# A change to a kernel

A Trainium2 kernel in raw Bass. Each change is traced through the code before it is run; then its result is given, and at the end why.

## The inputs

From the reference program:

~~~python
kernel_name = 'mk_pixart_seq_d4_seqx_r4_32abc5'
~~~

The reference program's inputs, by name, type and shape:

~~~text
x: float32 [16, 256, 256]
cond_1024: float32 [16, 256]
ctx_1024: float32 [16, 77, 256]
mask_BxS2_bf1: bool [16, 77]
mask_SxS_bk0: bool [256, 256]
L0_xcond_adaLN_W: float32 [256, 2304]
L0_xcond_adaLN_b: float32 [2304]
L0_xcond_norm1_w: float32 [256]
L0_xcond_qkv_W: float32 [256, 768]
L0_xcond_attn_out_W: float32 [256, 256]
L0_xcond_normc_w: float32 [256]
L0_xcond_cq_W: float32 [256, 256]
L0_xcond_ck_W: float32 [256, 256]
L0_xcond_cv_W: float32 [256, 256]
L0_xcond_co_W: float32 [256, 256]
L0_xcond_norm2_w: float32 [256]
L0_xcond_mlp_W1: float32 [256, 1024]
L0_xcond_mlp_b1: float32 [1024]
L0_xcond_mlp_W2: float32 [1024, 256]
L0_xcond_mlp_b2: float32 [256]
L1_xcond_Wq: float32 [256, 256]
L1_xcond_bq: float32 [256]
L1_xcond_Wkv: float32 [256, 512]
L1_xcond_bkv: float32 [512]
L1_xcond_Wp: float32 [256, 256]
L1_xcond_bp: float32 [256]
L1_xcond_Wss_q: float32 [256, 512]
L1_xcond_bss_q: float32 [512]
L1_xcond_Wss_kv: float32 [256, 512]
L1_xcond_bss_kv: float32 [512]
L2_xcond_W_mod: float32 [256, 1536]
L2_xcond_b_mod: float32 [1536]
L2_xcond_W_qkv: float32 [256, 768]
L2_xcond_b_qkv: float32 [768]
L2_xcond_W_proj: float32 [256, 256]
L2_xcond_b_proj: float32 [256]
L2_xcond_W_qc: float32 [256, 256]
L2_xcond_b_qc: float32 [256]
L2_xcond_W_kvc: float32 [256, 512]
L2_xcond_b_kvc: float32 [512]
L2_xcond_W_cproj: float32 [256, 256]
L2_xcond_b_cproj: float32 [256]
L2_xcond_W_mlp1: float32 [256, 1024]
L2_xcond_b_mlp1: float32 [1024]
L2_xcond_W_mlp2: float32 [1024, 256]
L2_xcond_b_mlp2: float32 [256]
L3_xcond_ln1_w: float32 [512, 256]
L3_xcond_ln1_b: float32 [512]
L3_xcond_ln2_w: float32 [512, 256]
L3_xcond_ln2_b: float32 [512]
L3_xcond_ln3_w: float32 [512, 256]
L3_xcond_ln3_b: float32 [512]
L3_xcond_qkv_w: float32 [768, 256]
L3_xcond_sa_out_w: float32 [256, 256]
L3_xcond_q_w: float32 [256, 256]
L3_xcond_k_w: float32 [256, 256]
L3_xcond_v_w: float32 [256, 256]
L3_xcond_ca_out_w: float32 [256, 256]
L3_xcond_ffn_w1: float32 [1024, 256]
L3_xcond_ffn_b1: float32 [1024]
L3_xcond_ffn_w2: float32 [256, 1024]
L3_xcond_ffn_b2: float32 [256]
~~~

## The kernel

This version passes the check below. Parts that the changes do not touch are left out, as marked.

~~~python
from contextlib import ExitStack
import concourse.bass as bass
from concourse import mybir
F32 = mybir.dt.float32
F32R = mybir.dt.float32r
BF16 = mybir.dt.bfloat16
U8 = mybir.dt.uint8
ALU = mybir.AluOpType
ACT = mybir.ActivationFunctionType
AX_X = mybir.AxisListType.X
P = 128
B, S, D = 16, 256, 256
H, HD = 16, 16
CTX = 77
CTXP = CTX + 1
FF = 4 * D
TC = S // P
FC = D // P
FFC = FF // P
PAIRS = H // 2
SCALE = HD ** -0.5
MASKED = 2.0 ** 120
VW = 32
VC = HD + 1
HG = P // VW
NG = H // HG
HALVES = 2
PER_HALF = NG // HALVES
SLOTS = 6
# ... lines 30 to 35 left out
QUERIES = 4
# ... lines 37 to 75 stand in the diff
HOP = {"pe": 0.29, "act": 0.21, "dve": 0.14, "pool": 0.12, "sp": 0.1}
TABLE = 1.28
ISSUE = {"ldw": 2.5, "zq": 0.63, "lh": 1.26, "ll": 0.63, "sd": 0.63}
TILES = {"S": "rows", "ST": "rows", "W": "columns"}
# ... lines 80 to 82 left out
    whole, mask, context = blk.whole, 1 if blk.mask else 0, not blk.whole and j == 1
# ... lines 84 to 114 left out
    def __init__(self, job, k, blk, name, j, eng, after, fill):
        self.job, self.li, self.seq, self.slot = job, job // B, job % B, job % SLOTS
        self.k, self.blk, self.name, self.j, self.eng, self.fill = k, blk, name, j, eng, fill
        self.after = [a for a in after if a is not None]
        self.before, self.cost = [], cost(blk, name, j)
        self.takes, self.gives = rings_of(blk, name, j)
        self.buf = self.n = None
        self.prior, self.got, self.times = {}, {}, {}
def rings_of(blk, name, j):
    takes, gives = (), ()
# ... lines 125 to 152 left out
    if name == "ldx":
        takes += ("x_in",)
# ... lines 155 to 160 stand in the diff
    if name == "W" and j == NG - 1:
        gives += ("own",) if blk.whole else ("cross",)
    if name == "pv":
        takes, gives = takes + ("back",), gives + ("gen",)
# ... lines 165 to 173 left out
class Program:
    def __init__(self):
        self.step, self.steps, self.ends, self.weights = {}, [], {}, {}
        for job in range(len(LAYERS) * B):
            self.job_steps(job)
        for st in self.steps:
            for a in st.after:
                a.before.append(st)
        for st in reversed(self.steps):
            st.rank = st.cost + HOP[st.eng] + max([b.rank for b in st.before if b.job == st.job], default=0.0)
        self.run()
    def add(self, job, k, blk, name, j, eng, after, fill=None):
        st = Step(job, k, blk, name, j, eng, after, fill)
        self.step[job, k, name, j] = st
# ... lines 188 to 208 stand in the diff
            ln = add("ln", 0, "dve", [last, left])
            nx = add("nx", 0, "dve", [add("rs", 0, "pool", [ln])])
            xT = add("xT", 0, "pe", [nx])
            xe = add("xe", 0, "act", [xT], xT)
            xb = add("xb", 0, "pool", [nx, ready, gate, None if k else kept]) if blk.out_bias else None
# ... lines 214 to 226 stand in the diff
            up = add("up", j, "pe", [xe, ready])
            ups.append(add("ge", j, "act", [up], up))
        for c in range(TC):
# ... lines 230 to 236 stand in the diff
            low = add("lo", j, "dve", [high], None if blk.rope else fill)
            none = add("zq", j, "sp", [xe]) if j == 0 else None
            return [add("lh", j, "sp", [add("ph", j, "act", [high]), none]), add("ll", j, "sp", [add("pw", j, "sp", [low]), none])]
        if blk.whole:
            qkv = add("qkv", 0, "pe", [xe, ready])
            queries = high_and_low(0, qkv)
            qkv = add("qkv", 1, "pe", [xe, ready, qkv])
            keys = high_and_low(1, qkv)
# ... lines 245 to 260 stand in the diff
        for u in range(blk.uses):
            rows = add("S", u, "pe", queries + keys)
# ... lines 263 to 280 left out
        for h in range(HALVES if blk.whole else 1):
            atT = add("atT", h, "pe", divided[h:h + 1] if blk.whole else divided)
            joined.append(add("ae", h, "act", [atT], atT))
        out = add("out", 0, "pe", joined)
# ... lines 285 to 295 stand in the diff
        table, now, events, left = None, 0.0, [], len(self.steps)
        for st in self.steps:
# ... lines 298 to 312 left out
            was, self.tiles = self.tiles, TILES.get(st.name, "whole")
# ... lines 314 to 324 left out
        while left:
            started = False
            for eng in ENGINES:
                if busy[eng] > now + 1e-9:
                    continue
# ... lines 330 to 336 stand in the diff
                if st.name in loads:
                    loads[st.name] += 1
# ... lines 339 to 384 left out
            for b in st.before:
                missing[b] -= 1
                if not missing[b]:
                    could[b.eng].append(b)
        self.length = now
        for order in self.order.values():
            seen = {}
            for st in order:
                for key in ((st.name, st.slot, st.j), (st.name, st.slot), st.name, (st.name, "rope", st.blk.rope),
                            (st.name, st.slot, "way", st.j, st.blk.whole or st.j == 0)):
                    seen[key] = seen.get(key, 0) + 1
                st.nth_part, st.nth, st.nth_all = seen[st.name, st.slot, st.j], seen[st.name, st.slot], seen[st.name]
                st.nth_rope = seen[st.name, "rope", st.blk.rope]
                st.nth_way = seen[st.name, st.slot, "way", st.j, st.blk.whole or st.j == 0]
def chunks_of(blk, h):
    return [h] if blk.whole else list(range(FC))
def column(n):
    return n % (PAIRS // FC) * FC + n // (PAIRS // FC)
def dit_stack(nc, a):
    plan = Program()
    step = plan.step
    keep = ExitStack()
    with keep:
        def sb(name, shape, dt=F32, stack=keep):
            return stack.enter_context(nc.sbuf_tensor(name, shape, dt))
        def sem(name):
            return keep.enter_context(nc.semaphore(name))
        def per_slot(name, shape, dt=F32):
            return [sb(f"{name}{s}", shape, dt) for s in range(SLOTS)]
# ... lines 414 to 416 left out
        gen = [keep.enter_context(nc.psum_tensor(f"gen{b}", [P, 512], F32)) for b in range(GEN)]
# ... lines 418 to 422 left out
        b_qk = sb("b_qk", [P, 6, FC])
        mod_all = sb("mod_all", [P, B, N_MOD * 2 * FC])
        maskq = sb("maskq", [P, 2, TC * S], BF16)
        maskk = sb("maskk", [P, 2, TC * S], BF16)
# ... lines 427 to 429 left out
        x_dram = nc.dram_tensor("x_scratch", (B, S, D), F32, kind="Internal").ap()
        parts_dram = nc.dram_tensor("parts_scratch", (SLOTS, 3, P, 2, FC * S), F32, kind="Internal").ap()
# ... lines 432 to 453 left out
        adaln_loaded = {key: sem(f"adaln_loaded_{key}") for key in ("L0", "L1q", "L1kv", "L2", "L3a", "L3b", "L3c")}
# ... lines 455 to 467 left out
        with ExitStack() as pro:
# ... lines 469 to 471 left out
            ada = {"L0": sb("ada0", [P, FC, 9 * D], F32, pro), "L1q": sb("ada1q", [P, FC, 2 * D], F32, pro),
                   "L1kv": sb("ada1kv", [P, FC, 2 * D], F32, pro), "L2": sb("ada2", [P, FC, 6 * D], F32, pro),
                   "L3a": sb("ada3a", [P, FC, 2 * D], F32, pro), "L3b": sb("ada3b", [P, FC, 2 * D], F32, pro),
                   "L3c": sb("ada3c", [P, FC, 2 * D], F32, pro)}
# ... lines 476 to 479 left out
            gates = sb("gates", [B, N_GATE * D], F32, pro)
# ... lines 481 to 507 left out
            with nc.Block() as block:
# ... lines 509 to 591 left out
                def _(pe):
# ... lines 593 to 611 left out
                    for g, (key, col, silu) in enumerate(gate_src):
                        c = siluT if silu else condT
                        out = banks[g // 2][0:B, g % 2 * D:g % 2 * D + D]
                        for kc in range(FC):
                            pe.matmul(out, c[:, kc, :], ada[key][:, kc, col:col + D], start=kc == 0, stop=False)
# ... lines 617 to 626 stand in the diff
        gate = [sb(f"gate{i}", [P, D]) for i in range(GATES)]
        xhat = per_slot("xhat", [P, TC, D])
# ... lines 629 to 639 stand in the diff
        rstd = per_slot("rstd", [P, TC])
        c_stats = per_slot("c_stats", [CTX, 6])
        c_mean_var = per_slot("c_mean_var", [CTX, 2])
        c_var_eps = per_slot("c_var_eps", [CTX, 1])
# ... lines 644 to 646 left out
        turned = [sb(f"turned{i}", [P, FC * S]) for i in range(TURNED)]
# ... lines 648 to 670 stand in the diff
        x_stored = slot_sems("x_stored")
        var_ready, rstd_ready, xhat_ready = (sem(n) for n in ("var_ready", "rstd_ready", "xhat_ready"))
        c_var_ready, c_rstd_ready, chat_ready = (sem(n) for n in ("c_var_ready", "c_rstd_ready", "chat_ready"))
        max_turned, hi_done, lo_done = (sem(n) for n in ("max_turned", "hi_done", "lo_done"))
        high_stored, low_stored, parts_placed = ([slot_sems(f"{n}{way}_") for way in range(3)]
# ... lines 676 to 679 left out
        rotated = sem("rotated")
        gen_full = [sem(f"gen_full{b}") for b in range(GEN)]
        gen_moved = [sem(f"gen_moved{b}") for b in range(GEN)]
        score_full = [sem(f"score_full{b}") for b in range(SCORES)]
        max_done = [sem(f"max_done{b}") for b in range(SCORES)]
# ... lines 685 to 707 stand in the diff
            return gen_full[fill.buf], fill.nf + 1
        def moved(fill):
            return gen_moved[fill.buf], fill.n + 1
        def score_filled(fill):
            return score_full[fill.buf], fill.nf + 1
# ... lines 713 to 719 stand in the diff
        def stored(job):
            st = plan.ends[job, "stx"]
# ... lines 722 to 728 left out
        def gate_of(st):
            return of(st, "ldg").got["gates"]
        def queries_of(st):
# ... lines 732 to 737 stand in the diff
            return rows_ready[st.j][st.slot], 16 * st.nth_part
        def width(st):
            return FC * CTXP if way(st) == 2 else FC * S
        def wait_parts(eng, st):
            eng.wait_ge(*stored_high(of(st, "ph", st.j)))
            eng.wait_ge(*stored_low(of(st, "pw", st.j)))
        def way(st):
            return st.j if st.blk.whole or st.j == 0 else 2
# ... lines 746 to 751 left out
        def stored_low(pw):
            return low_stored[way(pw)][pw.slot], 16 * pw.nth_way
# ... lines 754 to 760 stand in the diff
            return key_columns(t) if way(st) == 2 else t[:, :].rearrange("p (c k) -> p c k", c=FC)
        with nc.Block() as block:
            @block.sync
            def _(sp):
                def load_x(st):
# ... lines 766 to 771 left out
                    if st.li:
                        sp.wait_ge(*stored(st.job - B))
                    src = x_dram if st.li else a["x"]
                    sp.dma_start(x_in[buf][:, :, :], src[st.seq].rearrange("(c p) d -> p c d", p=P)).then_inc(x_loaded[buf], 16)
                def load_context(st):
# ... lines 777 to 785 stand in the diff
                    sp.dma_start(gate[buf][:, :], src).then_inc(gate_loaded[buf], 16)
                def store_low(st):
                    n = width(st)
                    sp.wait_ge(*lo_finished(of(st, "lo", st.j)))
                    sp.dma_start(parts_dram[st.slot, way(st), :, 1, 0:n], parts_of(st).bitcast(F32)[:, 1, 0:n]).then_inc(low_stored[way(st)][st.slot], 16)
                def rows_of(st):
                    stack = (lambda: queries_of(st), lambda: k_self[own(st)], lambda: k_cross[cross_of(st)])[way(st)]()
# ... lines 793 to 822 left out
                def store_x(st):
                    s = st.slot
                    sp.wait_ge(*moved(ends_in(st.job)))
                    dst = a["out"] if st.li == len(LAYERS) - 1 else x_dram
                    sp.dma_start(dst[st.seq].rearrange("(c p) d -> p c d", p=P), x[s][:, :, :]).then_inc(x_stored[s], 16)
                def load_weights(st):
# ... lines 829 to 836 stand in the diff
                    elif st.name == "ldc":
# ... lines 838 to 854 left out
                for s in range(SLOTS):
                    sp.wait_ge(x_stored[s], 16 * len(range(s, len(LAYERS) * B, SLOTS)))
            @block.tensor
            def _(pe):
# ... lines 859 to 867 stand in the diff
# ... lines 868 to 876 left out
                def project(out, xT, weight, cols):
                    for fc in range(FC):
                        mm = pe.matmul(out, xT[:, fc], weight[:, fc, cols], start=fc == 0, stop=fc == FC - 1)
                    return mm
# ... lines 881 to 888 left out
                def transpose_context(st):
# ... lines 890 to 897 left out
                    mm.then_inc(gen_full[st.buf], 1)
                def project_in(st):
                    s, blk, j = st.slot, st.blk, st.j
                    context = not blk.whole and j > 0
                    pe.wait_ge(*moved(of(st, "cT" if context else "xT")))
# ... lines 903 to 919 stand in the diff
                        for t in range(2):
                            rows, first = slice(64 * t, 64 * t + 64), 64 - 64 * half
# ... lines 922 to 1000 left out
                def transpose_output(st):
# ... lines 1002 to 1009 left out
                    mm.then_inc(gen_full[st.buf], 1)
                def project_out(st):
                    s, blk = st.slot, st.blk
                    for h in range(HALVES if blk.whole else 1):
# ... lines 1014 to 1020 stand in the diff
                    pe.wait_ge(*moved(of(st, "xT")))
                    wait_weights(st)
                    buf = fill(st)
# ... lines 1024 to 1030 stand in the diff
                    for j in range(FFC // 2):
# ... lines 1032 to 1038 stand in the diff
                        transpose_tokens(st)
# ... lines 1040 to 1060 left out
            def _(act):
# ... lines 1062 to 1070 left out
                        act.wait_ge(weighed, before.nth_all)
                def store_high(st):
                    n = width(st)
                    act.wait_ge(hi_done, of(st, "hi", st.j).nth_all)
# ... lines 1075 to 1081 stand in the diff
                for st in plan.order["act"]:
                    s, blk, j = st.slot, st.blk, st.j
                    if st.name == "xe":
# ... lines 1085 to 1088 left out
                        else:
                            ins = act.copy(xnT[s][:, :, :], buf[:, :].rearrange("p (f t) -> p f t", f=FC))
                        ins.then_inc(gen_moved[st.fill.buf], 1)
                    elif st.name == "ce":
# ... lines 1093 to 1101 stand in the diff
                        if blk.whole:
# ... lines 1103 to 1134 left out
                    elif st.name == "pv":
# ... lines 1136 to 1139 left out
                        act.copy(oT[st.buf][:, :, :], pv).then_inc(gen_moved[st.fill.buf], 1)
                    elif st.name == "ae":
                        act.wait_ge(*filled(st.fill))
                        chunks = chunks_of(blk, j)
# ... lines 1144 to 1152 stand in the diff
                        fn = ACT.Gelu_apprx_tanh if blk.gelu == "tanh" else ACT.Gelu
                        for i in range(2):
                            ins = act.activation(hT[:, 2 * j + i, :], gen[st.fill.buf][:, i * S:i * S + S], fn, bias=b1[:, 2 * j + i:2 * j + i + 1])
                        ins.then_inc(gen_moved[st.fill.buf], 1)
            @block.gpsimd
            def _(pool):
                n_gated, read = 0, None
                for st in plan.order["pool"]:
                    s, blk = st.slot, st.blk
                    if st.name == "rs":
                        pool.wait_ge(var_ready, of(st, "ln").nth_all)
                        pool.tensor_tensor(rstd[s][:, :], var_eps[s][:, :], minus_half[:, :], ALU.pow).then_inc(rstd_ready, 1)
                    elif st.name == "crs":
                        pool.wait_ge(c_var_ready, of(st, "cl").nth_all)
                        pool.tensor_tensor(c_rstd[s][:, :], c_var_eps[s][:, :], minus_half[0:CTX, 0:1], ALU.pow).then_inc(c_rstd_ready, 1)
                    elif st.name == "xb":
# ... lines 1169 to 1176 stand in the diff
                                pool.wait_ge(biased, read.nth_all)
                            n_gated, read = n_gated + 1, st
                            pool.tensor_tensor(gated_bias[:, :], add[:, :], gate[gate_of(st)][:, :], ALU.mult).then_inc(gated, 1)
# ... lines 1180 to 1183 left out
            def _(dve):
# ... lines 1185 to 1189 left out
                def statistics(st):
# ... lines 1191 to 1195 left out
                    for c in range(TC):
                        ins = dve.bn_stats(stats[s][:, c, :], src[:, c, :])
                    link(ins)
                    dve.memset(pause[:, :], 0.0)
# ... lines 1200 to 1206 stand in the diff
                    for c in range(TC):
                        ins = dve.tensor_scalar(xhat[s][:, c, :], src[:, c, :], mean_var[s][:, c, 0:1], rstd[s][:, c:c + 1],
                                                ALU.subtract, ALU.mult)
                    ins.then_inc(xhat_ready, 1)
                def context_statistics(st):
                    s, ctx = st.slot, of(st, "ldc")
                    dve.wait_ge(*loaded_context(ctx))
# ... lines 1214 to 1220 stand in the diff
                    dve.tensor_scalar(ctx[:, :], ctx[:, :], c_mean_var[s][:, 0:1], c_rstd[s][:, 0:1],
                                      ALU.subtract, ALU.mult).then_inc(chat_ready, 1)
                def turn(st):
# ... lines 1224 to 1236 left out
                    link(dve.tensor_tensor(other, other, table(st, sinT), ALU.mult))
# ... lines 1238 to 1248 stand in the diff
                    dve.wait_ge(hi_done, of(st, "hi", j).nth_all)
                    if st.blk.rope:
                        value = by_chunk(st, turned[of(st, "rt", j).got["turned"]])
                        dve.tensor_tensor(low, value, high, ALU.subtract).then_inc(lo_done, 1)
# ... lines 1253 to 1255 left out
                    if st.blk.qkv_bias:
                        for c in range(FC):
                            ins = dve.scalar_tensor_tensor(out=low[:, c, :], in0=bank[:, c, :], scalar=qk_bias_of(st)[:, c:c + 1],
                                                           in1=high[:, c, :], op0=ALU.add, op1=ALU.subtract)
                    else:
# ... lines 1261 to 1273 stand in the diff
                            dve.wait_ge(weighed, before.nth_all)
                        dve.tensor_tensor(v_cross[cross_of(st)][:, :, 0:HD], src, vb, ALU.add).then_inc(gen_moved[st.fill.buf], 1)
                        return
# ... lines 1277 to 1283 stand in the diff
                    ins.then_inc(gen_moved[st.fill.buf], 1)
# ... lines 1285 to 1369 left out
    def get(name):
        return np.ascontiguousarray(inputs[name])
# ... lines 1372 to 1389 left out
    mask = np.asarray(inputs["mask_SxS_bk0"])
# ... lines 1391 to 1423 left out
~~~

## The check

Each version is built for the chip and then run in the instruction-level simulator with its race detector on. The run must end, and the outputs must be finite and agree with the reference within bounds. A version can fail by a data race, a semaphore race, a deadlock, NaN or inf, wrong values, a read of memory that it has not written, or a refusal by the build. The simulator fills memory that was never written with NaN and refuses most reads of bytes that still belong to an earlier tile.

## Change 1, to the kernel above

~~~diff
--- before.py
+++ after.py
@@ -37,39 +37,33 @@
 CROSS = 3
 GATES = 2
 OWN = 2
-MAXIMA = 3
+MAXIMA = 2
 X_IN = 2
 CTX_IN = 2
+CTX_T = 2
 class Block:
-    def __init__(self, kind, mod=None, rope=False, mask=False, gate=None, qkv_bias=False, out_bias=False,
-                 ctx=None, ctx_mod=None, gelu=None):
-        self.kind, self.mod, self.rope, self.mask, self.gate = kind, mod, rope, mask, gate
-        self.qkv_bias, self.out_bias, self.ctx, self.ctx_mod, self.gelu = qkv_bias, out_bias, ctx, ctx_mod, gelu
+    def __init__(self, of, kind, area, eps, mod=None, rope=None, mask=False, gate=None, qk_bias=None, out_bias=False,
+                 ctx=None, ctx_mod=None, gelu=None, behind=None):
+        self.of, self.kind, self.area, self.eps, self.behind = of, kind, area, eps, behind
+        self.mod, self.rope, self.mask, self.gate = mod, rope, mask, gate
+        self.qk_bias, self.out_bias, self.ctx, self.ctx_mod, self.gelu = qk_bias, out_bias, ctx, ctx_mod, gelu
+        self.qkv_bias = qk_bias is not None
         self.whole = kind == "self"
         self.uses = PAIRS if self.whole else PAIRS // 2
         self.per_group = 2 if self.whole else 1
-class Layer:
-    def __init__(self, name, eps, rope_period, mod0, mods, gate0, gates, blocks):
-        self.name, self.eps, self.rope_period, self.blocks = name, eps, rope_period, blocks
-        self.mod0, self.mods, self.gate0, self.gates = mod0, mods, gate0, gates
-        self.kinds = [b.kind for b in blocks]
 LAYERS = [
-    Layer("L0", 1e-5, P, 0, 3, 0, 3, [
-        Block("self", mod=0, rope=True, mask=True, gate=0),
-        Block("cross", mod=1, gate=1, mask=True, ctx="raw"),
-        Block("mlp", mod=2, gate=2, out_bias=True, gelu="tanh")]),
-    Layer("L1", 1e-5, None, 3, 2, None, 0, [
-        Block("cross", mod=0, qkv_bias=True, out_bias=True, ctx="norm", ctx_mod=1)]),
-    Layer("L2", 1e-6, None, 5, 2, 3, 2, [
-        Block("self", mod=0, qkv_bias=True, out_bias=True, gate=0),
-        Block("cross", qkv_bias=True, out_bias=True, ctx="norm"),
-        Block("mlp", mod=1, gate=1, out_bias=True, gelu="tanh")]),
-    Layer("L3", 1e-5, S, 7, 3, None, 0, [
-        Block("self", mod=0, rope=True),
-        Block("cross", mod=1, rope=True, ctx="raw"),
-        Block("mlp", mod=2, out_bias=True, gelu="erf")]),
+    [Block("L0", "self", "A", 1e-5, mod=0, rope=P, mask=True, gate=0),
+     Block("L0", "cross", "B", 1e-5, mod=1, gate=1, mask=True, ctx="raw"),
+     Block("L0", "mlp", "M", 1e-5, mod=2, gate=2, out_bias=True, gelu="tanh")],
+    [Block("L1", "cross", "C", 1e-5, mod=3, qk_bias=0, out_bias=True, ctx="norm", ctx_mod=4, behind=(0, 0)),
+     Block("L2", "self", "A", 1e-6, mod=5, qk_bias=2, out_bias=True, gate=3),
+     Block("L2", "cross", "B", 1e-6, qk_bias=4, out_bias=True, ctx="norm"),
+     Block("L2", "mlp", "M", 1e-6, mod=6, gate=4, out_bias=True, gelu="tanh")],
+    [Block("L3", "self", "C", 1e-5, mod=7, rope=S),
+     Block("L3", "cross", "A", 1e-5, mod=8, rope=S, ctx="raw"),
+     Block("L3", "mlp", "M", 1e-5, mod=9, out_bias=True, gelu="erf")],
 ]
-KINDS = ["self", "cross", "mlp"]
+AREAS = ["A", "B", "C", "M"]
 N_MOD = 10
 N_GATE = 5
 ENGINES = ("pe", "act", "dve", "pool", "sp")
@@ -155,6 +149,10 @@
     if name == "ldc":
         takes += ("ctx_in",)
     if name == "cT":
+        takes += ("ctxT",)
+    if name == "qkv" and j == 2 and not blk.whole:
+        gives += ("ctxT",)
+    if name == "cT":
         gives += ("ctx_in",)
     if name == "W" and j % PER_HALF == 0:
         takes += ("gen",)
@@ -188,21 +186,22 @@
         self.steps.append(st)
         return st
     def load_weights(self, li):
-        for k, blk in enumerate(LAYERS[li].blocks):
-            before = [i for i in range(li) if blk.kind in LAYERS[i].kinds]
-            users = [self.ends[before[-1] * B + seq, blk.kind] for seq in range(B)] if before else []
-            self.weights[li, blk.kind] = self.add(li * B, k, blk, "ldw", 0, "sp", users)
+        for k, blk in enumerate(LAYERS[li]):
+            before = blk.behind or max(((i, n) for i in range(li + 1) for n in range(len(LAYERS[i]))
+                                        if (i, n) < (li, k) and LAYERS[i][n].area == blk.area), default=None)
+            users = [self.ends[before[0] * B + seq, before[1]] for seq in range(B)] if before else []
+            self.weights[li, k] = self.add(li * B, k, blk, "ldw", 0, "sp", users)
     def job_steps(self, job):
         li, seq = job // B, job % B
-        layer, first = LAYERS[li], LAYERS[li].blocks[0]
+        layer, first = LAYERS[li], LAYERS[li][0]
         if seq == 0:
             self.load_weights(li)
         left = self.ends.get((job - SLOTS, "job"))
         kept = self.ends.get((job - SLOTS, "stx"))
-        last = self.add(job, 0, first, "ldx", 0, "sp", [self.ends.get((job - B, "stx"))])
+        last = early = self.add(job, 0, first, "ldx", 0, "sp", [self.ends.get((job - B, "stx"))])
         gate_free = left
-        for k, blk in enumerate(layer.blocks):
-            ready = self.weights[li, blk.kind]
+        for k, blk in enumerate(layer):
+            ready = self.weights[li, k]
             def add(name, j, eng, after, fill=None):
                 return self.add(job, k, blk, name, j, eng, after, fill)
             gate = add("ldg", 0, "sp", [gate_free]) if blk.gate is not None else None
@@ -214,13 +213,14 @@
             if blk.kind == "mlp":
                 last = self.mlp_steps(add, xe, xb, ready)
             else:
-                last = self.attention_steps(add, blk, job, xe, [xb, gate, None if k else kept], ready)
-            self.ends[job, blk.kind] = last
+                last = self.attention_steps(add, blk, job, xe, [xb, gate, None if k else kept], ready, early)
+            self.ends[job, k] = last
+            early = xe
             gate_free = last if gate else gate_free
             if k == 0:
                 (xb or last).gives += ("x_in",)
         self.ends[job, "job"] = last
-        self.ends[job, "stx"] = self.add(job, len(layer.blocks) - 1, blk, "stx", 0, "sp", [last])
+        self.ends[job, "stx"] = self.add(job, len(layer) - 1, blk, "stx", 0, "sp", [last])
     def mlp_steps(self, add, xe, xb, ready):
         ups, last = [], None
         for j in range(FFC // 2):
@@ -230,7 +230,7 @@
             down = add("down", c, "pe", ups)
             last = add("res", c, "dve", [down, xb, last], down)
         return last
-    def attention_steps(self, add, blk, job, xe, ready_x, ready):
+    def attention_steps(self, add, blk, job, xe, ready_x, ready, early):
         def high_and_low(j, fill):
             value = add("rt", j, "dve", [fill], fill) if blk.rope else None
             high = add("hi", j, "act", [value or fill])
@@ -245,16 +245,15 @@
             qkv = add("qkv", 2, "pe", [xe, ready, qkv])
             value = add("ve", 2, "dve" if blk.qkv_bias else "act", [qkv], qkv)
         else:
-            before = self.ends.get((job - SLOTS, "qkv2"))
-            ctx = add("ldc", 0, "sp", [])
+            ctx = add("ldc", 0, "sp", [early])
             if blk.ctx == "norm":
                 cl = add("cl", 0, "dve", [ctx])
                 ctx = add("cn", 0, "dve", [add("crs", 0, "pool", [cl])])
-            cT = add("cT", 0, "pe", [ctx, ready, before])
+            cT = add("cT", 0, "pe", [ctx, ready])
             ce = add("ce", 0, "act", [cT], cT)
             qkv = add("qkv", 1, "pe", [ce, ready])
             keys = high_and_low(1, qkv)
-            qkv = self.ends[job, "qkv2"] = add("qkv", 2, "pe", [ce, ready, qkv])
+            qkv = add("qkv", 2, "pe", [ce, ready, qkv])
             value = add("ve", 2, "dve" if blk.qkv_bias else "act", [qkv], qkv)
             queries = high_and_low(0, add("qkv", 0, "pe", [xe, ready]))
         n, maxima, exps = blk.uses // HALVES, [], []
@@ -285,11 +284,11 @@
         return add("res", 0, "dve", [out] + ready_x, out)
     def run(self):
         rings = {"gen": GEN, "score": SCORES, "back": BACKS, "hid": 1, "parts": PARTS, "turned": TURNED, "own": OWN,
-                 "max": MAXIMA, "queries": QUERIES, "cross": CROSS, "gates": GATES, "x_in": X_IN, "ctx_in": CTX_IN}
+                 "max": MAXIMA, "queries": QUERIES, "cross": CROSS, "gates": GATES, "x_in": X_IN, "ctx_in": CTX_IN, "ctxT": CTX_T}
         empty = {ring: [(b, None) for b in range(n)] for ring, n in rings.items()}
         probs, held, taken, signals, emptied, given = [(b, None) for b in range(PROBS)], {}, {}, {}, {}, {}
         owner, issued, halves = None, 0, []
-        busy, loads = {eng: 0.0 for eng in ENGINES}, {"ldx": 0, "ldc": 0}
+        busy, loads = {eng: 0.0 for eng in ENGINES}, {"ldx": 0}
         could = {eng: [] for eng in ENGINES}
         missing = {st: len(st.after) for st in self.steps}
         self.order, self.tiles = {eng: [] for eng in ENGINES}, "whole"
@@ -330,7 +329,7 @@
                 can = [st for st in could[eng] if startable(st)]
                 if not can:
                     continue
-                st = min(can, key=lambda st: (9 * st.job - st.rank - 2 * (eng == "pe" and TILES.get(st.name, "whole") == self.tiles), 0))
+                st = min(can, key=lambda st: (12 * st.job - st.rank - 4 * (eng == "pe" and TILES.get(st.name, "whole") == self.tiles), 0))
                 could[eng].remove(st)
                 self.order[eng].append(st)
                 started = True
@@ -617,10 +616,11 @@
                         mm = pe.matmul(out, ones16[:, :], gate_bias[:, g * D:g * D + D], start=False, stop=True)
                         if g % 2 or g == N_GATE - 1:
                             mm.then_inc(gate_sum_done, 1)
-        w = {"qkv": sb("w_qkv", [P, FC, 3 * D]), "so": sb("w_so", [P, FC, D]), "cq": sb("w_cq", [P, FC, D]),
-             "ckv": sb("w_ckv", [P, FC, 2 * D]), "co": sb("w_co", [P, FC, D]),
-             "w1": sb("w_w1", [P, FC, FF]), "w2": sb("w_w2", [P, FFC, D])}
-        bias = {key: sb(f"b_{key}", [P, D]) for key in ("qkv", "so", "ckv", "co", "b2")}
+        shapes = {"q": [P, FC, D], "kv": [P, FC, 2 * D], "out": [P, FC, D], "w1": [P, FC, FF], "w2": [P, FFC, D]}
+        w = {area: {part: sb(f"w_{part}{area}", shapes[part]) for part in (("w1", "w2") if area == "M" else ("q", "kv", "out"))}
+             for area in AREAS if area != "C"}
+        w["C"] = {"q": maskk[:, :, :].bitcast(F32), "kv": sb("w_kvC", shapes["kv"]), "out": maskq[:, :, :].bitcast(F32)}
+        bias = {key: sb(f"b_{key}", [P, D]) for key in ("qkv", "so", "ckv", "co", "b2", "ckv1", "co1")}
         b1 = sb("b_b1", [P, FFC])
         x_in = [sb(f"x_in{i}", [P, TC, D]) for i in range(X_IN)]
         x = per_slot("x", [P, TC, D])
@@ -629,11 +629,11 @@
         xnT = per_slot("xnT", [P, FC, S])
         at, delta, atT = xhat, xhat, xnT
         ctx_in = [sb(f"ctx_in{i}", [CTX, D]) for i in range(CTX_IN)]
-        ctxT = per_slot("ctxT", [P, FC, CTX])
+        ctxT = [sb(f"ctxT{i}", [P, FC, CTX]) for i in range(CTX_T)]
         q_stack = [sb(f"q_stack{i}", [P, PAIRS, S], F32R) for i in range(QUERIES)]
         maxT = [sb(f"maxT{i}", [4 * PAIRS, TC, P], F32R) for i in range(MAXIMA)]
         row_max = per_slot("row_max", [P, TC, H])
-        rsum = per_slot("rsum", [P, TC, H])
+        rsum = row_max
         stats = per_slot("stats", [P, TC, 6])
         mean_var = per_slot("mean_var", [P, TC, 2])
         var_eps = per_slot("var_eps", [P, TC])
@@ -648,23 +648,19 @@
         hT = sb("hT", [P, FFC, S])
         oT = [sb(f"oT{i}", [P, PER_HALF, S]) for i in range(BACKS)]
         probs = [sb(f"probs{b}", [P, 4, S]) for b in range(PROBS)]
-        weight_loads = [
-            {"qkv": ["L0_qkv"], "so": ["L0_so"], "cq": ["L0_cq"], "ckv": ["L0_ck", "L0_cv"], "co": ["L0_co"],
-             "w1": ["L0_w1"], "w2": ["L0_w2"]},
-            {"cq": ["L1_cq"], "ckv": ["L1_ckv"], "co": ["L1_co"]},
-            {"qkv": ["L2_qkv"], "so": ["L2_so"], "cq": ["L2_cq"], "ckv": ["L2_ckv"], "co": ["L2_co"],
-             "w1": ["L2_w1"], "w2": ["L2_w2"]},
-            {"qkv": ["L3_qkv"], "so": ["L3_so"], "cq": ["L3_cq"], "ckv": ["L3_ck", "L3_cv"], "co": ["L3_co"],
-             "w1": ["L3_w1"], "w2": ["L3_w2"]}]
-        bias_loads = [
-            {"b2": "L0_b2", "b1": "L0_b1"},
-            {"ckv": "L1_bkv", "co": "L1_bo"},
-            {"qkv": "L2_bqkv", "so": "L2_bso", "ckv": "L2_bkv", "co": "L2_bo", "b2": "L2_b2", "b1": "L2_b1"},
-            {"b2": "L3_b2", "b1": "L3_b1"}]
-        block_of = {"qkv": "self", "so": "self", "cq": "cross", "ckv": "cross", "co": "cross", "w1": "mlp", "w2": "mlp",
-                    "b2": "mlp", "b1": "mlp"}
-        out_bias = {"self": "so", "cross": "co", "mlp": "b2"}
-        w_loaded = {kind: sem(f"w_loaded_{kind}") for kind in KINDS}
+        weight_loads = {("L0", "self"): ["L0_qkv", "L0_so"], ("L0", "cross"): ["L0_cq", "L0_ck", "L0_cv", "L0_co"],
+                        ("L0", "mlp"): ["L0_w1", "L0_w2"],
+                        ("L1", "cross"): ["L1_cq", "L1_ckv", "L1_co"],
+                        ("L2", "self"): ["L2_qkv", "L2_so"], ("L2", "cross"): ["L2_cq", "L2_ckv", "L2_co"],
+                        ("L2", "mlp"): ["L2_w1", "L2_w2"],
+                        ("L3", "self"): ["L3_qkv", "L3_so"], ("L3", "cross"): ["L3_cq", "L3_ck", "L3_cv", "L3_co"],
+                        ("L3", "mlp"): ["L3_w1", "L3_w2"]}
+        bias_loads = {("L0", "mlp"): {"b2": "L0_b2", "b1": "L0_b1"},
+                      ("L1", "cross"): {"ckv": "L1_bkv", "co": "L1_bo"},
+                      ("L2", "self"): {"qkv": "L2_bqkv", "so": "L2_bso"}, ("L2", "cross"): {"ckv": "L2_bkv", "co": "L2_bo"},
+                      ("L2", "mlp"): {"b2": "L2_b2", "b1": "L2_b1"},
+                      ("L3", "mlp"): {"b2": "L3_b2", "b1": "L3_b1"}}
+        w_loaded = {area: sem(f"w_loaded_{area}") for area in AREAS}
         x_loaded = [sem(f"x_loaded{i}") for i in range(X_IN)]
         ctx_loaded = [sem(f"ctx_loaded{i}") for i in range(CTX_IN)]
         gate_loaded = [sem(f"gate_loaded{i}") for i in range(GATES)]
@@ -685,23 +681,38 @@
         exp_done = [sem(f"exp_done{b}") for b in range(SCORES)]
         weighed = sem("weighed")
         dve_link = sem("dve_link")
-        def weight_dmas(li, kind):
-            out = []
-            for key, names in weight_loads[li].items():
-                if block_of[key] == kind:
-                    width = w[key].shape[2] // len(names)
-                    for i, name in enumerate(names):
-                        out.append((w[key][:, :, i * width:(i + 1) * width], a[name].rearrange("(c p) n -> p c n", p=P)))
-            for key, name in bias_loads[li].items():
-                if block_of[key] == kind:
-                    if key == "b1":
-                        out.append((b1[:, :], a[name]))
-                    else:
-                        n = a[name].shape[0]
-                        out.append((bias[key][:, :], a[name][n - D:n].partition_broadcast(P)))
-            return out
-        loads_through = {kind: [16 * sum(len(weight_dmas(j, kind)) for j in range(li + 1)) for li in range(len(LAYERS))]
-                         for kind in KINDS}
+        def weight_dmas(blk):
+            out, tiles = [], w[blk.area]
+            names = weight_loads[blk.of, blk.kind]
+            wide = [a[name].rearrange("(c p) n -> p c n", p=P) for name in names]
+            if blk.kind == "mlp":
+                out += [(tiles["w1"], wide[0]), (tiles["w2"], wide[1])]
+            elif blk.whole:
+                out += [(tiles["q"], wide[0][:, :, 0:D]), (tiles["kv"], wide[0][:, :, D:3 * D]), (tiles["out"], wide[1])]
+            else:
+                out.append((tiles["q"], wide[0]))
+                width = 2 * D // (len(names) - 2)
+                for i, src in enumerate(wide[1:-1]):
+                    out.append((tiles["kv"][:, :, i * width:(i + 1) * width], src))
+                out.append((tiles["out"], wide[-1]))
+            for key, name in bias_loads.get((blk.of, blk.kind), {}).items():
+                if key == "b1":
+                    out.append((b1, a[name]))
+                else:
+                    n = a[name].shape[0]
+                    out.append((bias_tile(blk, key), a[name][n - D:n].partition_broadcast(P)))
+            return [(dst[:, :] if len(dst.shape) == 2 else dst[:, :, :], src) for dst, src in out]
+        def bias_tile(blk, key):
+            return bias[key + "1" if blk.of == "L1" else key]
+        def out_bias_of(blk):
+            return bias_tile(blk, {"self": "so", "cross": "co", "mlp": "b2"}[blk.kind])
+        counted, loads_through = dict.fromkeys(AREAS, 0), {}
+        for blocks in LAYERS:
+            for blk in blocks:
+                counted[blk.area] += 16 * len(weight_dmas(blk))
+                loads_through[blk] = counted[blk.area]
+        def weights_loaded(blk):
+            return w_loaded[blk.area], loads_through[blk]
         def of(st, name, j=0):
             return step[st.job, st.k, name, j]
         def filled(fill):
@@ -713,7 +724,7 @@
         def x_of(st):
             return x_in[of(st, "ldx").got["x_in"]] if st.k == 0 else x[st.slot]
         def x_step(st):
-            blk = LAYERS[st.li].blocks[st.k - 1]
+            blk = LAYERS[st.li][st.k - 1]
             return step[st.job, st.k - 1, "down", TC - 1] if blk.kind == "mlp" else step[st.job, st.k - 1, "out", 0]
         def ends_in(job):
             return plan.ends[job, "job"].fill
@@ -732,6 +743,8 @@
             return q_stack[of(st, "zq").got["queries"]]
         def cross_of(st):
             return of(st, "qkv", 1).got["cross"]
+        def context_of(st):
+            return of(st, "cT").got["ctxT"]
         def own(st):
             return of(st, "qkv", 1).got["own"]
         def rows_placed(st):
@@ -754,7 +767,7 @@
         def placed(low):
             return parts_placed[way(low)][low.slot], 16 * (3 if low.j else 4) * low.nth_way
         def qk_bias_of(st):
-            return b_qk[:, (0 if st.li == 1 else 2 if st.blk.whole else 4) + st.j, :]
+            return b_qk[:, st.blk.qk_bias + st.j, :]
         def key_columns(t):
             return t[:, 0:FC * CTXP].rearrange("p (c k) -> p c k", c=FC)[:, :, 0:CTX]
         def by_chunk(st, t):
@@ -777,9 +790,11 @@
                     buf, freed = st.got["ctx_in"], st.prior["ctx_in"]
                     if freed is not None:
                         sp.wait_ge(*filled(freed))
+                    if st.k:
+                        sp.wait_ge(*moved(step[st.job, st.k - 1, "xT", 0]))
                     sp.dma_start(ctx_in[buf][:, :], a["ctx"][st.seq]).then_inc(ctx_loaded[buf], 16)
                 def load_gate(st):
-                    buf, at_col = st.got["gates"], (LAYERS[st.li].gate0 + st.blk.gate) * D
+                    buf, at_col = st.got["gates"], st.blk.gate * D
                     if st.prior["gates"] is not None:
                         sp.wait_ge(*moved(st.prior["gates"].fill))
                     src = gates_dram[st.seq, at_col:at_col + D].partition_broadcast(P)
@@ -829,8 +844,8 @@
                     if st.after:
                         done = max(st.after, key=lambda res: res.nth_all)
                         sp.wait_ge(*moved(done.fill))
-                    for dst, src in weight_dmas(st.li, st.blk.kind):
-                        sp.dma_start(dst, src).then_inc(w_loaded[st.blk.kind], 16)
+                    for dst, src in weight_dmas(st.blk):
+                        sp.dma_start(dst, src).then_inc(w_loaded[st.blk.area], 16)
                 for st in plan.order["sp"]:
                     if st.name == "ldx":
                         load_x(st)
@@ -859,9 +874,9 @@
                 pe.wait_ge(init_done, 1)
                 loaded = {}
                 def wait_weights(st):
-                    if loaded.get(st.blk.kind) != st.li:
-                        loaded[st.blk.kind] = st.li
-                        pe.wait_ge(w_loaded[st.blk.kind], loads_through[st.blk.kind][st.li])
+                    if loaded.get(st.blk.area) != st.blk:
+                        loaded[st.blk.area] = st.blk
+                        pe.wait_ge(*weights_loaded(st.blk))
                 def fill(st):
                     if st.n:
                         pe.wait_ge(gen_moved[st.buf], st.n)
@@ -903,17 +918,16 @@
                     wait_weights(st)
                     buf = fill(st)
                     if j < 2:
-                        weight, at_col = (w["qkv"], j * D) if blk.whole else (w["ckv"], 0) if context else (w["cq"], 0)
-                        xT, out = ctxT[s] if context else xnT[s], by_chunk(st, buf)
+                        weight, xT, out = w[blk.area]["kv" if j else "q"], ctxT[context_of(st)] if context else xnT[s], by_chunk(st, buf)
                         for c in range(FC):
-                            cols = slice(at_col + c * P, at_col + c * P + P)
+                            cols = slice(c * P, c * P + P)
                             for fc in range(FC):
                                 mm = pe.matmul(out[:, c, :], weight[:, fc, cols], xT[:, fc, :], start=fc == 0, stop=fc == FC - 1)
                     elif context:
-                        mm = project(buf[0:CTX, 0:D], ctxT[s], w["ckv"], slice(D, 2 * D))
+                        mm = project(buf[0:CTX, 0:D], ctxT[context_of(st)], w[blk.area]["kv"], slice(D, 2 * D))
                     else:
                         for c in range(TC):
-                            mm = project(buf[:, c * D:c * D + D], xnT[s][:, :, c * P:c * P + P], w["qkv"], slice(2 * D, 3 * D))
+                            mm = project(buf[:, c * D:c * D + D], xnT[s][:, :, c * P:c * P + P], w[blk.area]["kv"], slice(D, 2 * D))
                     mm.then_inc(gen_full[st.buf], 1)
                 def add_mask(buf, mask):
                     for half in range(2):
@@ -1014,7 +1028,7 @@
                         pe.wait_ge(*moved(of(st, "atT", h)))
                     buf = fill(st)
                     for c in range(TC):
-                        mm = project(buf[:, c * D:c * D + D], atT[s][:, :, c * P:c * P + P], w["so" if blk.whole else "co"], slice(0, D))
+                        mm = project(buf[:, c * D:c * D + D], atT[s][:, :, c * P:c * P + P], w[blk.area]["out"], slice(0, D))
                     mm.then_inc(gen_full[st.buf], 1)
                 def mlp_up(st):
                     s, j = st.slot, st.j
@@ -1024,7 +1038,7 @@
                     for i in range(2):
                         col = (2 * j + i) * P
                         for fc in range(FC):
-                            mm = pe.matmul(buf[:, i * S:i * S + S], w["w1"][:, fc, col:col + P], xnT[s][:, fc, :],
+                            mm = pe.matmul(buf[:, i * S:i * S + S], w["M"]["w1"][:, fc, col:col + P], xnT[s][:, fc, :],
                                            start=fc == 0, stop=fc == FC - 1)
                     mm.then_inc(gen_full[st.buf], 1)
                 def mlp_down(st):
@@ -1032,7 +1046,7 @@
                         pe.wait_ge(*moved(of(st, "up", j)))
                     buf, c = fill(st), st.j
                     for j in range(FFC):
-                        mm = pe.matmul(buf[:, 0:D], hT[:, j, c * P:c * P + P], w["w2"][:, j, :], start=j == 0, stop=j == FFC - 1)
+                        mm = pe.matmul(buf[:, 0:D], hT[:, j, c * P:c * P + P], w["M"]["w2"][:, j, :], start=j == 0, stop=j == FFC - 1)
                     mm.then_inc(gen_full[st.buf], 1)
                 for st in plan.order["pe"]:
                     if st.name == "xT":
@@ -1075,7 +1089,7 @@
                     act.dma_start(parts_dram[st.slot, way(st), :, 0, 0:n], parts_of(st).bitcast(F32)[:, 0, 0:n]).then_inc(high_stored[way(st)][st.slot], 16)
                 def modulated(st, out, buf, pair, width, stride):
                     for fc in range(FC):
-                        col = (LAYERS[st.li].mod0 + pair) * 2 * FC + fc
+                        col = pair * 2 * FC + fc
                         ins = act.activation(out[:, fc, :], buf[:, fc * stride:fc * stride + width], ACT.Identity,
                                              bias=mod_all[:, st.seq, col + FC:col + FC + 1], scale=mod_all[:, st.seq, col:col + 1])
                     return ins
@@ -1093,9 +1107,9 @@
                         act.wait_ge(*filled(st.fill))
                         buf = gen[st.fill.buf]
                         if blk.ctx_mod is not None:
-                            ins = modulated(st, ctxT[s], buf, blk.ctx_mod, CTX, P)
+                            ins = modulated(st, ctxT[context_of(st)], buf, blk.ctx_mod, CTX, P)
                         else:
-                            ins = act.copy(ctxT[s][:, :, :], buf[:, 0:FC * P].rearrange("p (f t) -> p f t", f=FC)[:, :, 0:CTX])
+                            ins = act.copy(ctxT[context_of(st)][:, :, :], buf[:, 0:FC * P].rearrange("p (f t) -> p f t", f=FC)[:, :, 0:CTX])
                         ins.then_inc(gen_moved[st.fill.buf], 1)
                     elif st.name == "ve":
                         act.wait_ge(*filled(st.fill))
@@ -1144,9 +1158,9 @@
                         src = gen[st.fill.buf][:, 0:len(chunks) * S].rearrange("p (f t) -> p f t", t=S)
                         act.copy(atT[s][:, chunks[0]:chunks[-1] + 1, :], src).then_inc(gen_moved[st.fill.buf], 1)
                     elif st.name == "ge":
-                        if loaded[0] != st.li:
-                            loaded[0] = st.li
-                            act.wait_ge(w_loaded["mlp"], loads_through["mlp"][st.li])
+                        if loaded[0] != blk:
+                            loaded[0] = blk
+                            act.wait_ge(*weights_loaded(blk))
                         if st.prior.get("hid") is not None:
                             act.wait_ge(*filled(st.prior["hid"]))
                         act.wait_ge(*filled(st.fill))
@@ -1169,8 +1183,8 @@
                         pool.wait_ge(xhat_ready, of(st, "nx").nth_all)
                         if st.k == 0 and st.job >= SLOTS:
                             pool.wait_ge(*stored(st.job - SLOTS))
-                        pool.wait_ge(w_loaded[blk.kind], loads_through[blk.kind][st.li])
-                        add = bias[out_bias[blk.kind]]
+                        pool.wait_ge(*weights_loaded(blk))
+                        add = out_bias_of(blk)
                         if blk.gate is not None:
                             pool.wait_ge(*loaded_gate(st))
                             if read is not None:
@@ -1200,7 +1214,7 @@
                     for c in range(TC):
                         ins = dve.bn_aggr(mean_var[s][:, c, :], stats[s][:, c, :])
                     link(ins)
-                    dve.tensor_scalar(var_eps[s][:, :], mean_var[s][:, :, 1], LAYERS[st.li].eps, None, ALU.add).then_inc(var_ready, 1)
+                    dve.tensor_scalar(var_eps[s][:, :], mean_var[s][:, :, 1], st.blk.eps, None, ALU.add).then_inc(var_ready, 1)
                 def normalise(st):
                     s, src = st.slot, x_of(st)
                     dve.wait_ge(rstd_ready, of(st, "rs").nth_all)
@@ -1214,7 +1228,7 @@
                     link(dve.bn_stats(c_stats[s][:, :], ctx_in[ctx.got["ctx_in"]][:, :]))
                     dve.memset(pause[:, :], 0.0)
                     link(dve.bn_aggr(c_mean_var[s][:, :], c_stats[s][:, :]))
-                    dve.tensor_scalar(c_var_eps[s][:, :], c_mean_var[s][:, 1:2], LAYERS[st.li].eps, None, ALU.add).then_inc(c_var_ready, 1)
+                    dve.tensor_scalar(c_var_eps[s][:, :], c_mean_var[s][:, 1:2], st.blk.eps, None, ALU.add).then_inc(c_var_ready, 1)
                 def context_normalise(st):
                     s, ctx = st.slot, ctx_in[of(st, "ldc").got["ctx_in"]]
                     dve.wait_ge(c_rstd_ready, of(st, "crs").nth_all)
@@ -1238,11 +1252,11 @@
                     dve.wait_ge(*moved(fill))
                     dve.tensor_tensor(value, value, other, ALU.add).then_inc(rotated, 1)
                 def by_period(st, t):
-                    return key_columns(t) if way(st) == 2 else t[:, :].rearrange("p (r k) -> p r k", k=LAYERS[st.li].rope_period)
+                    return key_columns(t) if way(st) == 2 else t[:, :].rearrange("p (r k) -> p r k", k=st.blk.rope)
                 def table(st, t):
                     if way(st) == 2:
                         return t[:, 0:CTX].unsqueeze(1).to_broadcast([P, FC, CTX])
-                    period = LAYERS[st.li].rope_period
+                    period = st.blk.rope
                     return t[:, 0:period].unsqueeze(1).to_broadcast([P, FC * S // period, period])
                 def low_part(st):
                     s, j, high, low = st.slot, st.j, by_chunk(st, parts_of(st)[:, 0, :]).bitcast(F32), by_chunk(st, parts_of(st)[:, 1, :])
@@ -1261,13 +1275,13 @@
                         ins = dve.tensor_tensor(low, bank, high, ALU.subtract)
                     ins.then_inc(gen_moved[st.fill.buf], 1)
                 def wait_bias(st):
-                    dve.wait_ge(w_loaded[st.blk.kind], loads_through[st.blk.kind][st.li])
+                    dve.wait_ge(*weights_loaded(st.blk))
                 def values(st):
                     s = st.slot
                     dve.wait_ge(*filled(st.fill))
                     wait_bias(st)
                     if not st.blk.whole:
-                        vb = bias["ckv"][0:CTX, :].rearrange("p (h d) -> p h d", d=HD)
+                        vb = bias_tile(st.blk, "ckv")[0:CTX, :].rearrange("p (h d) -> p h d", d=HD)
                         src = gen[st.fill.buf][0:CTX, 0:D].rearrange("p (h d) -> p h d", d=HD)
                         before = of(st, "qkv", 1).prior["cross"]
                         if before is not None:
@@ -1277,7 +1291,7 @@
                     before = of(st, "qkv", 1).prior["own"]
                     if before is not None:
                         dve.wait_ge(weighed, before.nth_all)
-                    vb = bias["qkv"][:, :].rearrange("p (h d) -> p h d", d=HD)
+                    vb = bias_tile(st.blk, "qkv")[:, :].rearrange("p (h d) -> p h d", d=HD)
                     for c in range(TC):
                         src = gen[st.fill.buf][:, c * D:c * D + D].rearrange("p (h d) -> p h d", d=HD)
                         ins = dve.tensor_tensor(v_self[own(st)][:, c, :, 0:HD], src, vb, ALU.add)
~~~

### Trace

1. Hunks in order.
   - Constants: `MAXIMA` 3→2, new ring `CTX_T = 2`. `Block` gains `of`, `area`, `eps`, `behind`; `rope` turns from a flag into a period; `Layer` goes, and L1 and L2 become one job of four blocks.
   - `rings_of`: ring `ctxT`, taken by `cT`, given by cross `qkv` 2.
   - Plan: weights keyed `(li, k)`, order by `area` or `behind`; `ldc` after `early`; ring table, `loads` and priority changed.
   - Tiles: `w` by area, area C lying over `maskk` and `maskq`; biases `ckv1`, `co1`; `ctxT` by ring; `rsum = row_max`.
   - Load tables, `w_loaded[area]`, `loads_through[blk]`, `qk_bias`, `eps`, `mod`, gate columns.
   - Engine code: new weight operands, new ctxT index, `load_context` waits for an earlier `xT`, `by_period` and `table` use `blk.rope`.

2. Weight shapes. `maskk` is [128, 2, 512] BF16, 2048 bytes per partition; as F32 it is [128, 2, 256], exactly `[P, FC, D]`. The same holds for `maskq`. Self loads columns 0:256 into `q` and 256:768 into `kv`; `project_in` takes `kv` columns 0:256 at j=1 and 256:512 at j=2. Cross L0 has four names, so width is 512//2 = 256; L1 and L2 have three, so width 512. The operands match their sources.

3. Does any area get overwritten while in use? A: L0 self, then (1,1) behind (0,0), then (2,1) behind (1,1). B: (0,1), (1,2). M: (0,2), (1,3), (2,2). C: (1,0) behind (0,0), then (2,0) behind (1,0). Each `ldw` waits with `sp.wait_ge(*moved(done.fill))` for the `res` of highest `nth_all`; DVE runs in order and each `res` follows the PE's `out` or `down`. That closes the areas' own tiles. L1's biases have tiles of their own, so L2's loads cannot disturb them.

4. Do masks survive their last use? The L0 self uses end before its `res`, which (0,0) covers. L0 cross also has `mask=True`; whether its mask lies in `maskq` and `maskk` is decided in lines left out, so this stays unsettled.

5. Counts on `w_loaded`. L0 self gives 3 DMAs, 48; L2 self gives 3 + 2 bias loads, so 128 through L2; L3 cross adds 4, so 192. `counted` takes them in the order of loading within an area. Later loads come after users that waited for the earlier ones, so a wait names one prefix. No fault.

6. `ctxT` reuse: `cT` takes a buffer only after the planned `qkv` 2 that gave it, both on PE. `ce` waits `filled(st.fill)` of `cT`, and the Trainium skill's tensor page states that matmuls complete in program order. So the old reads are over before ACT writes.

7. `load_context`: for k > 0 it waits on `moved` of the earlier block's `xT`, which `early = xe` plans before it; for k = 0 `early` is `ldx` on the same queue. The buffer wait on `filled(freed)` stays. No cycle is seen here.

8. `rsum = row_max`: whether half 0's sums can reach columns of maxima still to be read depends on the left-out maximum and division code. Open. Space: weights grow from 32 to 36 KiB and biases by 2 KiB, while ctxT gives back 2464 bytes, maxT 1024, rsum 768; for the tiles printed here net growth is 1888 bytes, small.

9. `rope` as a period: who else reads it? `high_and_low` and `low_part` test truth only, and P and S are both true. `by_period` gives 512/128 or 512/256 rows, correct for each. But the unchanged counting loop has the key `(st.name, "rope", st.blk.rope)`, and `st.nth_rope = seen[st.name, "rope", st.blk.rope]`. Formerly L0 and L3 both had `True` and shared one count. Now L0 counts under 128 and L3 under 256.

10. What does `nth_rope` count for? `low_part` with rope ends in `.then_inc(lo_done, 1)`; without rope it increments `gen_moved`. So `lo_done` advances once per `lo` of any rope block, whatever the period. `store_low` waits `sp.wait_ge(*lo_finished(of(st, "lo", st.j)))`. The body of `lo_finished` is left out, but `nth_all` would include non-rope `lo` steps and `nth` is per slot; `nth_rope` is the one printed count that fits `lo_done`.

11. With numbers: L0 self has two `lo` per job, 16 jobs, so `lo_done` reaches 32. L3 self and cross add 32 + 32, 96 in all. The first L3 `lo` raises it to 33, the last to 96. Under the new key the first L3 wait asks for 1, a middle one for 32, the last for 64. The first 32 are met by L0's increments alone; every later one is met 32 increments too soon.

12. Does another wait hold the store back? In `store_low` the `lo_finished` wait is the only one printed; the next line is `sp.dma_start(parts_dram[...], parts_of(st)...[:, 1, 0:n])`, which reads the bytes that DVE writes as `low`. `store_high` waits on `hi_done`, on ACT, for the other half of the parts. The plan's `pw` after `low` edge sets queue order in the schedule and does not order SP against DVE at run time. Could a weight load cover it? L3 self's weights wait on L1's `res`, long before the `lo` concerned. So SP's read of the low half and DVE's write have nothing between them.

13. `rotated` is raised by every `rt`. If its wait also uses `nth_rope`, the ACT read of `turned` has the same fault; that wait is left out. The PE's use of placed parts counts store completions and would only pass on the early bytes.

14. Weighing: the stale count in L3 is on every schedule, and it rests on the inference that `lo_finished` uses `nth_rope`. Possible troubles with the cross mask or `rsum` are not established. The early wait is a plain threshold already reached, so the first thing expected is the race detector reporting SP's DMA read against DVE's write of the low parts, ahead of any value comparison. Forecast: data race.

Verdict before the run: it fails with a data race (chance of passing: 9 in 100).

### Result

The version failed with a data race.

~~~text
RaceCondition: Single-core race (core 0)
WRITE(parts_scratch) without proper synchronization with prior op READ(parts_scratch) that updates parts_placed2_4 to 176, but this WRITE only waited on parts_placed2_4 >= 144. Both are SDMA packets (numbered per (queue, engine) ring, over the whole run, in the order their producers registered them): prior is packets on HWDGE queue of SP (qSPDynamicHW) engines 0,1,2,3,4,5,6,7,8,9,10,11,12,13,14,15 (#632 on engine 0); current is packets on HWDGE queue of Activation (qActDynamicHW) engines 0,1,2,3,4,5,6,7,8,9,10,11,12,13,14,15 (#86 on engine 0): different DMA queues, and nothing but a waited sem [cut]
Prior Instruction I-1527 :  SP DMACopy out=[dt.float32@k_cross1_set+1872:[[2496, 32], [156, 4], [1, 156]]] in=[dt.float32@parts_scratch_set+1835008:[[1024, 32], [32768, 4], [1, 156]]] queue=qSPDynamicHW mode=Copy oob_is_err=True cce_op=AluOpType.bypass single_packet=False ant_dge_precooked=False  update:S[parts_placed2_4]+=16
Current Instruction I-27902 : ACT DMACopy wait:S[hi_done]>=87 out=[dt.float32@parts_scratch_set+1835008:[[1024, 128], [1, 156]]] in=[dt.float32@parts0_set:[[1024, 128], [1, 156]]] queue=qActDynamicHW mode=Copy oob_is_err=True cce_op=AluOpType.bypass single_packet=False ant_dge_precooked=True  update:S[high_stored2_4]+=16
~~~

## Trying a fix

SP's second placement of the fourth key set of slot 4, into `k_cross1`, raises `parts_placed2_4` to 176; ACT's `store_high` write of the same `parts_scratch` region knows only 144. A set is 3 × 16, so 144 ends set three and 192 ends set four. Jobs 4 and 10 give one set each, job 16 gives two (k = 0, k = 2), so the write is most likely job 22's, k = 0. Merging L1 and L2 with `ctx = add("ldc", 0, "sp", [early])` set this off: at k = 0 `early` is only `ldx`, which waits for no job of that slot's last round. Neither store waits for the old placement. A repair must order both behind 192. Holding `ldc` covers both stores and the per-slot `c_stats` tiles. Separately, step 9's `nth_rope` split is mended.

~~~diff
--- before.py
+++ after.py
@@ -246,5 +246,5 @@
             value = add("ve", 2, "dve" if blk.qkv_bias else "act", [qkv], qkv)
         else:
-            ctx = add("ldc", 0, "sp", [early])
+            ctx = add("ldc", 0, "sp", [early] + self.ends.get((job - SLOTS, "keys"), []))
             if blk.ctx == "norm":
                 cl = add("cl", 0, "dve", [ctx])
@@ -254,4 +254,5 @@
             qkv = add("qkv", 1, "pe", [ce, ready])
             keys = high_and_low(1, qkv)
+            self.ends[job, "keys"] = keys
             qkv = add("qkv", 2, "pe", [ce, ready, qkv])
             value = add("ve", 2, "dve" if blk.qkv_bias else "act", [qkv], qkv)
@@ -390,9 +391,9 @@
             seen = {}
             for st in order:
-                for key in ((st.name, st.slot, st.j), (st.name, st.slot), st.name, (st.name, "rope", st.blk.rope),
+                for key in ((st.name, st.slot, st.j), (st.name, st.slot), st.name, (st.name, "rope", st.blk.rope is not None),
                             (st.name, st.slot, "way", st.j, st.blk.whole or st.j == 0)):
                     seen[key] = seen.get(key, 0) + 1
                 st.nth_part, st.nth, st.nth_all = seen[st.name, st.slot, st.j], seen[st.name, st.slot], seen[st.name]
-                st.nth_rope = seen[st.name, "rope", st.blk.rope]
+                st.nth_rope = seen[st.name, "rope", st.blk.rope is not None]
                 st.nth_way = seen[st.name, st.slot, "way", st.j, st.blk.whole or st.j == 0]
 def chunks_of(blk, h):
@@ -793,4 +794,6 @@
                     if st.k:
                         sp.wait_ge(*moved(step[st.job, st.k - 1, "xT", 0]))
+                    elif st.job >= SLOTS:
+                        sp.wait_ge(*placed(plan.ends[st.job - SLOTS, "keys"][1]))
                     sp.dma_start(ctx_in[buf][:, :], a["ctx"][st.seq]).then_inc(ctx_loaded[buf], 16)
                 def load_gate(st):
~~~

The context load now follows the full placement count, and both stores follow the load through `cT`, `ce`, `qkv` and `hi`. The plan edge puts `lh` and `ll` before `ldc` on SP, so the new wait asks only for DMAs already issued. No tile grows. The schedule shifts, which could upset an order that held by luck, and faults later in L3 or in the masks may have been hidden. A pass is more likely than not. Chance of passing: 70 in 100.

The patched version passed the check.

The pass confirms that the extra order removes the race, in the simulator only, since the patched version was not run on a chip. "set this off" is false of `[early]`: the passing kernel had `add("ldc", 0, "sp", [])`, whose edge list was looser; part of what held the context work back was the edge to `cT` that the change drops. The patch cures the fault but orders more than it needs: it holds the whole context load, where waits in both stores, with plan edges that place the old copies first, would do. No run tested the `nth_rope` hunk alone.

## Why change 1 failed

The deciding rule, from the Trainium skill's DMA page and the message, is that only a waited completion semaphore orders DMAs on different queues. In the passing kernel too neither store has a wait of its own for the old placement. Its `before` edge from the slot's previous `qkv` 2 to `cT`, which the change drops, and PE's issue order likely put the new keys behind PE's own wait for the old placement. This is inferred, since PE's wait stands in left-out lines and the plan's order is not printed. A chip could be harmed: job 16's keys could be partly overwritten (not run).

The trace in hindsight. The trace reached the outcome by a cause other than the reported one; the reported pair was never examined. Step 14 decided it with "SP's DMA read against DVE's write of the low parts"; the report is ACT's DMA write of `parts_scratch` against SP's DMA read. Step 13 is false in "counts store completions": SP's copies out of `parts_scratch` raise `parts_placed`. Steps 6 and 7 stopped at `ctxT` and `ctx_in`; neither followed the dropped `before` edge of `cT` to the store.

Step 10 inferred the left-out `lo_finished`. The patched version counts all rope blocks together again, but no run shows whether the split count was a second fault. The counts of step 5 hold, those of step 8 hold for the tiles printed, and those of step 11 hold for a wait that reads `nth_rope`. The pass, with the aliases of steps 4 and 8 kept, settles those doubts in the simulator.

To carry over. When a per-slot DRAM scratch gets more users per job, or an edge to the slot's previous use is dropped from the plan, check that each new store is ordered, by its own wait or one before it, after the full semaphore count of all the previous use's reads. A read and a later write in the same ring, one queue of one DMA engine, need no such wait.
